# Output accumulation of the MLP phase: the residual add for the first tile of each early pair, shared among TensorE, ScalarE and VectorE

A Trainium2 kernel in raw Bass, reviewed for correctness before it was run.

## The reference

~~~python
import numpy as np
import jax
import jax.numpy as jnp
def _softmax(x, axis=-1):
    return jax.nn.softmax(x, axis=axis)
def _gelu(x):
    return jax.nn.gelu(x, approximate=True)
def _silu(x):
    return jax.nn.silu(x)
def _sigmoid(x):
    return jax.nn.sigmoid(x)
def _layernorm(x, axis=-1, eps=1e-05):
    m = jnp.mean(x, axis=axis, keepdims=True)
    v = jnp.var(x, axis=axis, keepdims=True)
    return (x - m) / jnp.sqrt(v + eps)
def _scatter_add(tgt, idx, src, axis=0):
    return tgt.at[idx].add(src)
def _segment_sum(src, seg, n):
    return jax.ops.segment_sum(src, seg, n)
kernel_name = 'mk_cond_resid_d1_seqx_r4_1c5ae6'
def setup_inputs(seed: int=0):
    np.random.seed(seed)
    _w = jnp.asarray
    def _rec_inputs():
        import jax
        import jax.numpy as jnp
        _rk = jax.random.key(seed)
        x = -5.13e-06 + 0.01765 * jax.random.normal(jax.random.fold_in(_rk, 1), (128, 64, 256), jnp.float32)
        _lenS = 64 - jax.random.randint(jax.random.fold_in(_rk, 7), (128,), 0, max(1, 64 // 4) + 1, jnp.int32)
        _lenS2 = 64 - jax.random.randint(jax.random.fold_in(_rk, 8), (128,), 0, max(1, 64 // 4) + 1, jnp.int32)
        cond_1024 = 0.0061147 + 1.02565 * jax.random.normal(jax.random.fold_in(_rk, 11), (128, 256), jnp.float32)
        return (x, cond_1024)
    x, cond_1024 = _rec_inputs()
    def _L0_cond_setup():
        import math
        import jax, jax.numpy as jnp
        import numpy as np
        EPS = 1e-07
        MAX_TANH_ARG = 1.0 - 1e-05
        def _norm(x):
            return jnp.sqrt(jnp.sum(x * x, axis=-1, keepdims=True)).clip(EPS)
        def logmap0(x):
            n = _norm(x)
            return jnp.arctanh(jnp.clip(n, EPS, MAX_TANH_ARG)) * x / n
        def expmap0(v):
            n = _norm(v)
            return jnp.tanh(n) * v / n
        def mobius_add(x, y):
            x2 = jnp.sum(x * x, -1, keepdims=True)
            y2 = jnp.sum(y * y, -1, keepdims=True)
            xy = jnp.sum(x * y, -1, keepdims=True)
            num = (1 + 2 * xy + y2) * x + (1 - x2) * y
            den = (1 + 2 * xy + x2 * y2).clip(EPS)
            return num / den
        def plin(x, w, b):
            return expmap0(logmap0(x) @ w + b)
        def layer_norm(x, eps=1e-06):
            m = x.mean(-1, keepdims=True)
            v = ((x - m) ** 2).mean(-1, keepdims=True)
            return (x - m) / jnp.sqrt(v + eps)
        def _beta(a, b):
            return math.exp(math.lgamma(a) + math.lgamma(b) - math.lgamma(a + b))
        D, H, FF = (256, 16, 1024)
        HD = D // H
        BETA_N = _beta(D / 2, 0.5)
        BETA_H = _beta(HD / 2, 0.5)
        def _to_heads(p):
            B, S, _ = p.shape
            t = logmap0(p).reshape(B, S, H, HD) * (BETA_H / BETA_N)
            return expmap0(jnp.transpose(t, (0, 2, 1, 3)))
        def _from_heads(ph):
            B, _, S, _ = ph.shape
            t = logmap0(ph) * (BETA_N / BETA_H)
            t = jnp.transpose(t, (0, 2, 1, 3)).reshape(B, S, D)
            return expmap0(t)
        key = jax.random.key(seed)
        ks = jax.random.split(key, 20)
        B, S = (4, 256)
        x = expmap0(0.02 * jax.random.normal(ks[0], (B, S, D), jnp.float32))
        t_emb = jax.random.normal(ks[1], (B, 1, D), jnp.float32)
        g = lambda k, sh: 0.02 * jax.random.normal(k, sh, jnp.float32)
        return {'x': x, 't_emb': t_emb, 'w_q': g(ks[2], (D, D)), 'b_q': jnp.zeros((D,), jnp.float32), 'w_k': g(ks[3], (D, D)), 'b_k': jnp.zeros((D,), jnp.float32), 'w_v': g(ks[4], (D, D)), 'b_v': jnp.zeros((D,), jnp.float32), 'w_o': g(ks[5], (D, D)), 'b_o': jnp.zeros((D,), jnp.float32), 'w_f1': g(ks[6], (D, FF)), 'b_f1': jnp.zeros((FF,), jnp.float32), 'w_f2': g(ks[7], (FF, D)), 'b_f2': jnp.zeros((D,), jnp.float32), 'w_ada': g(ks[8], (D, 6 * D)), 'b_ada': jnp.zeros((6 * D,), jnp.float32)}
    _L0_cond_all = _L0_cond_setup()
    _L0_cond_in = {k: v for k, v in _L0_cond_all.items() if k in ('w_q', 'b_q', 'w_k', 'b_k', 'w_v', 'b_v', 'w_o', 'b_o', 'w_f1', 'b_f1', 'w_f2', 'b_f2', 'w_ada', 'b_ada')}
    del _L0_cond_all
    return {'x': x, 'cond_1024': cond_1024, 'L0_cond_w_q': _L0_cond_in['w_q'], 'L0_cond_b_q': _L0_cond_in['b_q'], 'L0_cond_w_k': _L0_cond_in['w_k'], 'L0_cond_b_k': _L0_cond_in['b_k'], 'L0_cond_w_v': _L0_cond_in['w_v'], 'L0_cond_b_v': _L0_cond_in['b_v'], 'L0_cond_w_o': _L0_cond_in['w_o'], 'L0_cond_b_o': _L0_cond_in['b_o'], 'L0_cond_w_f1': _L0_cond_in['w_f1'], 'L0_cond_b_f1': _L0_cond_in['b_f1'], 'L0_cond_w_f2': _L0_cond_in['w_f2'], 'L0_cond_b_f2': _L0_cond_in['b_f2'], 'L0_cond_w_ada': _L0_cond_in['w_ada'], 'L0_cond_b_ada': _L0_cond_in['b_ada']}
def reference(x, cond_1024, L0_cond_w_q, L0_cond_b_q, L0_cond_w_k, L0_cond_b_k, L0_cond_w_v, L0_cond_b_v, L0_cond_w_o, L0_cond_b_o, L0_cond_w_f1, L0_cond_b_f1, L0_cond_w_f2, L0_cond_b_f2, L0_cond_w_ada, L0_cond_b_ada):
    import jax
    import jax.numpy as jnp
    def _L0_cond_ref(x, t_emb, w_q, b_q, w_k, b_k, w_v, b_v, w_o, b_o, w_f1, b_f1, w_f2, b_f2, w_ada, b_ada):
        import math
        import jax, jax.numpy as jnp
        import numpy as np
        EPS = 1e-07
        MAX_TANH_ARG = 1.0 - 1e-05
        def _norm(x):
            return jnp.sqrt(jnp.sum(x * x, axis=-1, keepdims=True)).clip(EPS)
        def logmap0(x):
            n = _norm(x)
            return jnp.arctanh(jnp.clip(n, EPS, MAX_TANH_ARG)) * x / n
        def expmap0(v):
            n = _norm(v)
            return jnp.tanh(n) * v / n
        def mobius_add(x, y):
            x2 = jnp.sum(x * x, -1, keepdims=True)
            y2 = jnp.sum(y * y, -1, keepdims=True)
            xy = jnp.sum(x * y, -1, keepdims=True)
            num = (1 + 2 * xy + y2) * x + (1 - x2) * y
            den = (1 + 2 * xy + x2 * y2).clip(EPS)
            return num / den
        def plin(x, w, b):
            return expmap0(logmap0(x) @ w + b)
        def layer_norm(x, eps=1e-06):
            m = x.mean(-1, keepdims=True)
            v = ((x - m) ** 2).mean(-1, keepdims=True)
            return (x - m) / jnp.sqrt(v + eps)
        def _beta(a, b):
            return math.exp(math.lgamma(a) + math.lgamma(b) - math.lgamma(a + b))
        D, H, FF = (256, 16, 1024)
        HD = D // H
        BETA_N = _beta(D / 2, 0.5)
        BETA_H = _beta(HD / 2, 0.5)
        def _to_heads(p):
            B, S, _ = p.shape
            t = logmap0(p).reshape(B, S, H, HD) * (BETA_H / BETA_N)
            return expmap0(jnp.transpose(t, (0, 2, 1, 3)))
        def _from_heads(ph):
            B, _, S, _ = ph.shape
            t = logmap0(ph) * (BETA_N / BETA_H)
            t = jnp.transpose(t, (0, 2, 1, 3)).reshape(B, S, D)
            return expmap0(t)
        ada = t_emb @ w_ada + b_ada
        sh_msa, sc_msa, g_msa, sh_mlp, sc_mlp, g_mlp = jnp.split(ada, 6, axis=-1)
        residual = x
        xn = layer_norm(logmap0(x))
        xm = expmap0(xn * (1 + sc_msa) + sh_msa)
        q = _to_heads(plin(xm, w_q, b_q))
        k = _to_heads(plin(xm, w_k, b_k))
        v = _to_heads(plin(xm, w_v, b_v))
        qt, kt, vt = (logmap0(q), logmap0(k), logmap0(v))
        scores = jnp.einsum('bhqd,bhkd->bhqk', qt, kt) / math.sqrt(HD)
        attn = jax.nn.softmax(scores, axis=-1)
        out_h = expmap0(jnp.einsum('bhqk,bhkd->bhqd', attn, vt))
        attn_out = plin(_from_heads(out_h), w_o, b_o)
        attn_t = g_msa * logmap0(attn_out)
        x = mobius_add(residual, expmap0(attn_t))
        residual = x
        xn = layer_norm(logmap0(x))
        xm = expmap0(xn * (1 + sc_mlp) + sh_mlp)
        ff = plin(plin(xm, w_f1, b_f1), w_f2, b_f2)
        ff_t = g_mlp * logmap0(ff)
        return mobius_add(residual, expmap0(ff_t))
    x = x + _L0_cond_ref(x, cond_1024[:, None, :], L0_cond_w_q, L0_cond_b_q, L0_cond_w_k, L0_cond_b_k, L0_cond_w_v, L0_cond_b_v, L0_cond_w_o, L0_cond_b_o, L0_cond_w_f1, L0_cond_b_f1, L0_cond_w_f2, L0_cond_b_f2, L0_cond_w_ada, L0_cond_b_ada)
    return x
_drawn_inputs = setup_inputs
def setup_inputs(seed=0):
    import zlib
    import numpy as np
    out = dict(_drawn_inputs(seed))
    spreads = {'L0_cond_b_q': (0.0, 0.8),
     'L0_cond_b_k': (0.0, 0.8),
     'L0_cond_b_v': (0.0, 0.1),
     'L0_cond_b_o': (0.0, 0.1),
     'L0_cond_b_f1': (0.0, 0.1),
     'L0_cond_b_f2': (0.0, 0.1),
     'L0_cond_b_ada': (0.0, 0.1)}
    factors = {'L0_cond_w_q': 7.81, 'L0_cond_w_k': 6.267}
    for name, (base, spread) in spreads.items():
        noise = np.random.default_rng([zlib.crc32(name.encode()), seed]).standard_normal(out[name].shape)
        drawn = base * np.exp(spread * noise) if base else spread * noise
        out[name] = jnp.asarray(drawn.astype(out[name].dtype))
    for name, factor in factors.items():
        out[name] = (out[name] * factor).astype(out[name].dtype)
    return out
~~~

## The kernel before

This version passed the check below.

Parts that the change does not touch are left out, as marked.

~~~python
import math
from contextlib import ExitStack
import numpy as np
import concourse.bass as bass
from concourse import mybir
F32 = mybir.dt.float32
BF16 = mybir.dt.bfloat16
F16 = mybir.dt.float16
ALU = mybir.AluOpType
ACT = mybir.ActivationFunctionType
AX = mybir.AxisListType
P = 128
EPS = 1e-7
EPS2 = 1e-14
LN_TINY = 1e-18
LN_EPS = 1e-6
MAX_ARG = float(np.float32(1.0 - 1e-5))
AM = 0.5 * math.log((1 + MAX_ARG) / (1 - MAX_ARG))
QK_UP = 64.0
SERIES_BELOW = 0.25
def _beta(a, b):
    return math.exp(math.lgamma(a) + math.lgamma(b) - math.lgamma(a + b))
# ... lines 23 to 26 left out
def build(nc, x, cond, w_q, b_q, w_k, b_k, w_v, b_v, w_o, b_o, w_f1, b_f1, w_f2, b_f2, w_ada, b_ada, out):
    B, S, D = x.shape
    FF = w_f1.shape[1]
    H = 16
    HD = D // H
    C = D // P
    FC = FF // P
    TB = P // S
    T = B // TB
    HALF = T // 2
    GROUP = 4
    RATIO = _beta(HD / 2, 0.5) / _beta(D / 2, 0.5)
    G = H // 2
    VW = HD + 1
    NF = 3 * H + 3
    SCALE = 1.0 / math.sqrt(HD)
    assert TB == 2 and C == 2 and H == 16 and HD == 16
    with ExitStack() as ctx:
        def sb(name, shape, dt=F32):
            return ctx.enter_context(nc.sbuf_tensor(name, shape, dt))
        def ps(name, shape):
            return ctx.enter_context(nc.psum_tensor(name, shape, F32))
        def sem(name):
            return ctx.enter_context(nc.semaphore(name))
        mod_dram = nc.dram_tensor("mod_rows", (B, 3 * D), F32).ap()
        mod2_dram = nc.dram_tensor("mod2_rows", (T // 2, TB, 2, 2 * D), F32).ap()
        gate2_dram = nc.dram_tensor("gate2_rows", (T // 2, TB, 2, D), F32).ap()
# ... lines 54 to 74 left out
        OUT_COLS = slice(P, P + D)
        NORM_COLS = slice(0, 4, 3)
# ... lines 77 to 168 left out
        p_s = ps("p_s", [P, 1024])
        s_bank = [p_s[:, 0:512], p_s[:, 512:1024], p_o[:, 0:512], p_o[:, 512:1024]]
        cond_in = sem("cond_in"); wada_in = sem("wada_in"); bada_in = sem("bada_in")
        w1_in = sem("w1_in"); w2_in = sem("w2_in"); b1_in = sem("b1_in")
# ... lines 173 to 195 left out
        oT_psum = sem("oT_psum"); oT_ready = sem("oT_ready")
        z_psum = sem("z_psum"); zg_ready = sem("zg_ready")
        xg_summed = sem("xg_summed"); z_squared = sem("z_squared"); zg_squared = sem("zg_squared")
        stats_kept = sem("stats_kept")
        late_step = sem("late_step"); late_asks = sem("late_asks"); late_answers = sem("late_answers"); late_made = sem("late_made")
        factors_made = sem("factors_made"); alpha_made = sem("alpha_made"); sums_made = sem("sums_made")
        moment_step = sem("moment_step")
        mod2_in = [sem(f"mod2_in{k}") for k in range(2)]
        gate2_in = [sem(f"gate2_in{k}") for k in range(2)]
        bias_cleared = sem("bias_cleared"); bo_part = sem("bo_part"); bo3_ready = sem("bo3_ready"); bias_part = sem("bias_part")
        xa_ready = sem("xa_ready"); x1_ready = sem("x1_ready"); ln2_half = sem("ln2_half")
        t2_ready = sem("t2_ready"); t2_squared = sem("t2_squared"); rt2_ready = sem("rt2_ready"); ct2_ready = sem("ct2_ready")
        t2s_ready = sem("t2s_ready"); t2T_psum = sem("t2T_psum"); t2T_ready = sem("t2T_ready")
        ff_psum = sem("ff_psum"); qf_ready = sem("qf_ready"); hh_ready = sem("hh_ready"); rh_ready = sem("rh_ready"); ch_ready = sem("ch_ready")
        ff_ready = sem("ff_ready"); fg_ready = sem("fg_ready")
        ff_squared = sem("ff_squared"); fg_squared = sem("fg_squared"); xf_summed = sem("xf_summed")
        rf_ready = sem("rf_ready"); fin_step = sem("fin_step"); fac_step = sem("fac_step"); th_ready = sem("th_ready")
        ina_ready = sem("ina_ready"); al2_ready = sem("al2_ready"); be2_ready = sem("be2_ready"); diag_ready = sem("diag_ready")
        be2_half = sem("be2_half"); out_psum = sem("out_psum"); out_ready = sem("out_ready"); out_stored = sem("out_stored"); tail_half = sem("tail_half"); tail_ready = sem("tail_ready")
        (MEAN, VAR, XX, R1, OMX, ALPHA, BETA, MEAN1, R2, XX1, OMX1, W0, W1_, W2_, W3, W4, W5, W6, W7, W8,
         W9, W10, W11, W12, W13, Y1, ZMEAN, ZVAR, COV, AA, AB2, BB) = range(32)
        VAR1 = Y0 = R1
        EARLY, LATE = slice(0, T - 2 * GROUP), slice(T - 2 * GROUP, T)
        cols = [slice(0, T)]
        def row(k):
            lo, hi = cols[0].start, cols[0].stop
            if k >= 26:
                return bn[:, :, :].rearrange("p t k -> p (t k)")[:, (k - 26) * T + lo:(k - 26) * T + hi]
            return arrays[:, k, lo:hi]
        x_t = x.rearrange("(t b) s d -> (b s) t d", b=TB)
        out_t = out.rearrange("(t b) s d -> (b s) t d", b=TB)
        def bcast(vec, n):
            return vec.rearrange("(a n) -> a n", a=1).broadcast_to([P, n])
        def mod_row(i, b, lo, hi):
            return mod_dram[bass.ds(TB * i + b, 1), lo:hi].broadcast_to([S, hi - lo])
        def pair_row(dram, i, b):
            row_ = dram[bass.ds(i, 1), b, :, :].rearrange("a j n -> a (j n)")
            return row_.broadcast_to([S, row_.shape[-1]])
        L_A, L_B, L_C, L_D, L_E, L_H, L_L, L_G = 0, 1, 2, 3, 4, 5, 6, 7
        FIRST = 8
        M_A, M_Q, M_B, M_N, M_P, M_F, M_D, M_O, M_S = 0, 1, 2, 6, 7, 8, 9, 10, 11
        TURN = 8
        TAIL = 3
        FIN_STEPS = 5
        FAC_STEPS = 12
        LAST_GROUP = HALF // GROUP - 1
        LATE_TANH, LATE_LN = 7, 20
        def run_slots(eng, slot, first, items, slots):
            for s in range(first):
                slot(s // 2, s % 2)
            with eng.Fori(first // 2, items // 2) as h:
                slot(h, 0)
                slot(h, 1)
            for s in range(items, slots):
                slot(s // 2, s % 2)
        def count(n):
            return min(n, T) if isinstance(n, int) else n
        def run_tiles(eng, slot):
            run_slots(eng, slot, FIRST, T, T + L_G)
        def run_pairs(eng, slot, last=M_O):
            for s in range(HALF + last):
                slot(s // TURN, s % TURN)
        def on(h, off, lag, items=T):
            return not isinstance(h, int) or 0 <= 2 * h + off - lag < items
        def at_start(h, off):
            return isinstance(h, int) and h == 0 and off == 0
        def last_tile(h, off, lag):
            return isinstance(h, int) and 2 * h + off - lag == T - 1
        def on2(h, off, lag):
            return not isinstance(h, int) or 0 <= TURN * h + off - lag < HALF
        def on_sum(h, off, lag):
            return not isinstance(h, int) or 0 <= TURN * h + off - lag < HALF - TAIL
        def group_at(h, off, lag):
            if (off - lag) % GROUP or not on2(h, off, lag):
                return None
            return (TURN // GROUP) * h + (off - lag) // GROUP
        def parity(off, lag):
            return ((off - lag) % TURN) // GROUP
        def boundary_stages(eng, step, tt, ts, stt, fused, reciprocal, ask, take, take_rsq):
            sm = lambda k: stats[:, cols[0], k]
# ... lines 276 to 282 left out
            def clipped_z():
                take_rsq(W4)
                ts(W4, W4, AM, ALU.mult, 1.0, ALU.min)
                tt(W5, W4, W4, ALU.mult)
                add(W0, row(W5), sm(3), ALU.mult)
# ... lines 288 to 356 left out
        def _(sp):
# ... lines 358 to 360 left out
            for k in range(8):
                n = T // 8
                sp.dma_start(x_all[:, n * k:n * k + n, :], x_t[:, n * k:n * k + n, :]).then_inc(x_in[k], 16)
            for k, (w, b) in enumerate(((w_q, b_q), (w_k, b_k), (w_v, b_v))):
                sp.dma_start(wqkv[:, :, k * D:k * D + D], w.rearrange("(c p) n -> p c n", p=P)).then_inc(wqkv_in, 16)
# ... lines 366 to 371 left out
            def slot(h, off):
# ... lines 373 to 377 left out
                if on(h, off, L_H):
# ... lines 379 to 382 left out
                    sp.sem_inc(rows_begun, 1)
                    sp.dma_start(qkTs[0 if last_tile(h, off, L_H) else k].rearrange("p a g n -> p (a g) n"),
                                 qk4s[k].rearrange("p a h r d -> p (a h r d)"), transpose=True).then_inc(qkT_in[k], 16)
                if on(h, off, L_H):
                    i, k = 2 * h + off - L_H, (off - L_H) % 2
# ... lines 388 to 391 left out
            def slot2(h, off):
                if on2(h, off, M_A):
                    i, k = TURN * h + off - M_A, (off - M_A) % 2
                    if i == 1:
                        sp.wait_ge(o_psum, T)
                    after(sp, t2_ready, 2 * (i - 1))
                    for b in range(TB):
                        sp.dma_start(mods2[k][S * b:S * b + S, :, :].rearrange("p j n -> p (j n)"),
                                     pair_row(mod2_dram, i, b)).then_inc(mod2_in[k], 16)
                if on2(h, off, M_Q):
                    i, k = TURN * h + off - M_Q, (off - M_Q) % 2
                    if i == 0:
                        sp.wait_ge(zg_ready, T)
                        sp.wait_ge(u_ready, T)
                    after(sp, fg_ready, 2 * (i - 1))
                    for b in range(TB):
                        sp.dma_start(gates2[k][S * b:S * b + S, :, :].rearrange("p j n -> p (j n)"),
                                     pair_row(gate2_dram, i, b)).then_inc(gate2_in[k], 16)
                if on2(h, off, M_S):
                    i = TURN * h + off - M_S
                    if on_sum(h, off, M_S):
                        sp.wait_ge(out_ready, i + 1)
                    else:
                        sp.wait_ge(tail_ready, 2 * (i - (HALF - TAIL)) + 2)
                    sp.dma_start(out_t[:, bass.ds(2 * i, 2), :], x_all[:, bass.ds(2 * i, 2), :]).then_inc(out_stored, 16)
            sp.wait_ge(ada_stored, 64)
            sp.wait_ge(t_ready, T)
            run_pairs(sp, slot2, M_S)
            sp.wait_ge(out_stored, 16 * HALF)
        @block.gpsimd
        def _(pool):
            pool.memset(ident[:, :], 0.0).then_inc(ident_made, 1)
            pool.wait_ge(ident_made, 1)
            pool.affine_select(out=ident[:, :], in_=ident[:, :], compare_op=ALU.not_equal, fill=1.0,
                               base=0, pattern=[[-1, P]], channel_multiplier=1).then_inc(ident_made, 1)
            pool.memset(c_fac[:, 0:2 * H], -0.5 * AM * QK_UP)
            pool.memset(c_fac[:, 2 * H:3 * H], -0.5 * AM / RATIO)
            pool.memset(c_fac[:, 3 * H:3 * H + 2], -0.5 * AM * RATIO * QK_UP)
            pool.memset(c_fac[:, 3 * H + 2:NF], -0.5 * AM)
            pool.memset(c_lim[:, 0:2], RATIO * QK_UP)
            pool.memset(c_lim[:, 2:3], 1.0)
# ... lines 433 to 489 left out
            def keep_stats(i, k):
                pool.wait_ge(z_squared, i + 1)
                pool.wait_ge(zg_squared, i + 1)
                pool.wait_ge(xg_summed, i + 1)
                pool.tensor_copy(stats[:, bass.ds(i, 1), :].rearrange("p a n -> p (a n)"), st[:, k, :]).then_inc(stats_kept, 1)
            def slot(h, off):
                if on(h, off, L_C):
# ... lines 497 to 515 left out
            def output_roots(g, q):
                pool.wait_ge(ff_squared, 2 * GROUP * g + 2 * GROUP)
                after(pool, fin_step, FIN_STEPS * (g - 1) + 1)
                pool.tensor_tensor(rf[:, :], fst[:, q, 0, :], c_mhalf[:, :], ALU.pow).then_inc(rf_ready, 1)
# ... lines 520 to 525 left out
            def scaled_sums(g, q):
                pool.wait_ge(th_ready, g + 1)
                pool.wait_ge(fin_step, FIN_STEPS * g + 5)
                pool.wait_ge(fg_squared, 2 * GROUP * g + 2 * GROUP)
                pool.wait_ge(xf_summed, 2 * GROUP * g + 2 * GROUP)
                f = lambda k: fin[:, k, :]
                fac_op(g, 0, pool.tensor_tensor(f(5), th[:, :], ina[:, :], ALU.mult))
# ... lines 533 to 710 left out
        def _(act):
# ... lines 712 to 714 left out
            for k in range(FC // 2):
                act.wait_ge(w1T_psum, k + 1)
                act.activation(w1T[:, 2 * k:2 * k + 2, :].rearrange("p c n -> p (c n)"),
                               s_bank[2 + k % 2][:, :], ACT.Copy).then_inc(w1T_made, 1)
            act.wait_ge(ada_psum, 1)
            act.activation(ada[:, 0:4 * D], p_qkv[:, :], ACT.Copy).then_inc(ada_made, 1)
            act.activation(ada[:, 4 * D:6 * D], p_oz[:, :], ACT.Copy).then_inc(ada_made, 1)
            act.wait_ge(ada_made, 2)
            act.dma_start(mod_dram[:, :], ada[:, 0:3 * D]).then_inc(mod_stored, 16)
# ... lines 724 to 745 left out
            act.wait_ge(ffw_psum, 1)
            act.activation(bb[:, :], p_t[:, 2:3], ACT.Copy).then_inc(ffw_made, 1)
            for m in range(C):
                act.activation(wff[:, m, OUT_COLS], p_s[:, m * 512:m * 512 + D], ACT.Copy).then_inc(ffw_made, 1)
                act.activation(wff[:, m, 3 * P * m:3 * P * m + P], s_bank[2 + m][:, m * P:m * P + P], ACT.Copy).then_inc(ffw_made, 1)
            act.activation(wff[:, 0, 3 * P:4 * P], s_bank[2][:, P:2 * P], ACT.Copy, scale=2.0).then_inc(ffw_made, 1)
            act.activation(bias_left[0:3, OUT_COLS], p_oz[0:3, 0:D], ACT.Copy).then_inc(ffw_made, 1)
            act.activation(bias_left[0:3, :].rearrange("p (b n) -> p b n", n=P)[:, NORM_COLS, :],
                           p_oz[0:3, D:2 * D].rearrange("p (b n) -> p b n", n=P), ACT.Copy, scale=2.0).then_inc(ffw_made, 1)
            def high_parts(i, k, half):
                act.wait_ge(qk_ready, 2 * i + 2)
                after(act, qkT_in[k], 16 * half)
                act.activation(qk4s[k][:, :, :, 0, :], qk[:, :].rearrange("p (a h d) -> p a h d", a=2, d=HD), ACT.Copy).then_inc(high_ready, 1)
            def evac_oT(i):
                act.wait_ge(oT_psum, i + 1)
                after(act, z_psum, i)
                act.activation(oT[:, :, :, :].rearrange("p e b s -> p b e s"), p_oz[:, 0:D].rearrange("p (b e s) -> p b e s", b=TB, e=2),
                               ACT.Copy).then_inc(oT_ready, 1)
            def evac_tT(i, k):
                act.wait_ge(tT_psum, i + 1)
                after(act, qkv_psum, i - 1)
                act.activation(tT[:, k, :, :].rearrange("p c n -> p (c n)"), p_t[:, 0:D], ACT.Copy).then_inc(tT_ready, 1)
            def square_u(i, k):
                act.wait_ge(u_ready, i + 1)
# ... lines 770 to 829 left out
            def scale_x(i, j):
# ... lines 831 to 833 left out
                after(act, x1_ready, n - 1)
                act.activation(xa[:, j, :], x_all[:, bass.ds(n, 1), :].rearrange("p a d -> p (a d)"), ACT.Copy,
                               scale=arrays[:, ALPHA, bass.ds(n, 1)]).then_inc(xa_ready, 1)
            act.wait_ge(alpha_made, 1)
            for j in range(2):
# ... lines 839 to 846 left out
            def clip_rows(i, j, k):
                act.wait_ge(ct2_ready, i + 1)
                after(act, qf_ready, 2 * (i - 1))
                after(act, t2T_psum, i - 1)
                act.activation(t2s[:, k, j, :], t2[:, k, j, :], ACT.Copy, scale=ct2[:, k, j:j + 1]).then_inc(t2s_ready, 1)
            def evac_t2T(i, k):
                act.wait_ge(t2T_psum, i + 1)
                after(act, ff_psum, 2 * (i - 1))
                act.activation(t2T[:, k, :, :, :].rearrange("p j c n -> p (j c n)"), p_t[:, :], ACT.Copy).then_inc(t2T_ready, 1)
            def square_ff(i, j, q, col):
                n = 2 * i + j
                act.wait_ge(ff_ready, n + 1)
                after(act, ff_squared, n - 1)
                act.activation(junk2[:, 1, j, :], ff[:, j, :], ACT.Square, accum_out=fst[:, q, 0, col + j:col + j + 1]).then_inc(ff_squared, 1)
            def square_fg(i, j, r, q, col):
                n = 2 * i + j
                act.wait_ge(fg_ready, n + 1)
                after(act, fg_squared, n - 1)
                act.activation(junk2[:, 2, j, :], fgs[r][:, j, :], ACT.Square, accum_out=fst[:, q, 1, col + j:col + j + 1]).then_inc(fg_squared, 1)
            def tanh_norm(g):
                act.wait_ge(fin_step, FIN_STEPS * g + 5)
                act.activation(th[:, :], fin[:, 4, :], ACT.Tanh).then_inc(th_ready, 1)
            def diagonals(i, j, k, q, col, g):
                if j == 0:
                    act.wait_ge(al2_ready, g + 1)
                    act.wait_ge(be2_ready, g + 1)
                    after(act, out_psum, i - 1)
                for n, fac2 in enumerate((al2, be2)):
                    act.activation(diags[k][j][n], ident[:, :], ACT.Copy, scale=fac2[:, q, col + j:col + j + 1]).then_inc(diag_ready, 1)
            def evac_out(i, k):
                act.wait_ge(out_psum, i + 1)
                act.activation(x_all[:, bass.ds(2 * i, 2), :].rearrange("p a d -> p (a d)"), s_bank[2 + k][:, :], ACT.Copy).then_inc(out_ready, 1)
            def slot2(h, off):
                slots = TURN * h + off
                if on2(h, off, M_A) and not at_start(h, off):
                    for j in range(2):
                        scale_x(slots - M_A, j)
                if on2(h, off, M_Q):
                    for j in range(2):
                        clip_rows(slots - M_Q, j, (off - M_Q) % 2)
                if on_sum(h, off, M_D):
                    diag_of = ((off - M_D) % 2, parity(off, M_D), 2 * ((off - M_D) % GROUP),
                               (TURN // GROUP) * h + (off - M_D) // GROUP)
                    diagonals(slots - M_D, 0, *diag_of)
                if on2(h, off, M_Q):
                    evac_t2T(slots - M_Q, (off - M_Q) % 2)
                if on_sum(h, off, M_D):
                    diagonals(slots - M_D, 1, *diag_of)
                if on_sum(h, off, M_O):
                    evac_out(slots - M_O, (off - M_O) % 2)
                if on2(h, off, M_A):
                    for j in range(2):
                        square_t2(slots - M_A, j, (off - M_A) % 2)
                if group_at(h, off, M_P) is not None:
                    tanh_norm(group_at(h, off, M_P))
                if slots == LATE_TANH:
# ... lines 903 to 910 left out
                if on2(h, off, M_B):
                    q, col = parity(off, M_B), 2 * ((off - M_B) % GROUP)
                    for j in range(2):
                        square_ff(slots - M_B, j, q, col)
                    for j in range(2):
                        square_fg(slots - M_B, j, (off - M_B) % TURN, q, col)
            act.preload_act_table_set("exp_and_others")
            act.wait_ge(factors_made, 1)
            run_pairs(act, slot2)
        @block.tensor
        def _(pe):
            pe.wait_ge(ident_made, 2)
            pe.wait_ge(cond_in, 16)
            for c in range(C):
                pe.transpose(p_t[:, c * P:c * P + P], condr[:, c * P:c * P + P], ident[:, :])
            pe.wait_ge(b1_in, 16)
            pe.transpose(p_t[:, D:D + FC], b1row, ident[0:FC, 0:FC]).then_inc(condT_psum, 1)
            pe.wait_ge(w1_in, 16)
            for k in range(FC // 2):
                after(pe, w1T_made, k - 1)
                for m in range(4):
                    fc, c = 2 * k + m // 2, m % 2
                    mm = pe.transpose(s_bank[2 + k % 2][:, m * P:m * P + P], w1[:, c, fc * P:fc * P + P], ident[:, :])
                mm.then_inc(w1T_psum, 1)
            pe.wait_ge(wada_in, 16)
# ... lines 936 to 1003 left out
            def attend(i, k):
# ... lines 1005 to 1008 left out
                for g in range(G):
                    for b in range(TB):
                        keys = slice(S * b, S * b + S)
                        for e in range(2):
                            col = 512 * b + g * VW
                            mm = pe.matmul(p_o[S * e:S * e + S, col:col + VW], pT[keys, e, g, :], v[keys, k, 2 * g + e, :],
                                           start=True, stop=True, skip_group_check=True)
                mm.then_inc(o_psum, 1)
            def slot(h, off):
                if isinstance(h, int) and 2 * h + off == 2:
                    pe.wait_ge(ffw_made, 8)
                if on(h, off, L_B):
# ... lines 1021 to 1035 left out
                if on(h, off, L_H):
                    scores(2 * h + off - L_H, qkTs[0 if last_tile(h, off, L_H) else (off - L_H) % 2])
                if on(h, off, L_L):
                    project_o(2 * h + off - L_L)
            run_tiles(pe, slot)
            def transpose_t2(i, k):
                pe.wait_ge(t2s_ready, 2 * i + 2)
                after(pe, t2T_ready, i)
                for m in range(4):
                    mm = pe.transpose(p_t[:, m * P:m * P + P], t2s[:, k, m // 2, (m % 2) * P:(m % 2) * P + P], ident[:, :])
                mm.then_inc(t2T_psum, 1)
            def inner_start(i, k):
                after(pe, qf_ready, 2 * (i - 1))
                after(pe, ff_ready, 2 * (i - 1))
                for j in range(2):
                    pe.matmul((p_qkv, p_s)[k][:, 512 * j:512 * j + 512], ones16[:, :], ff_bias[:, :], start=True, stop=False)
            def inner(i, j, k):
                pe.wait_ge(t2T_ready, i + 1)
                for c in range(C):
                    mm = pe.matmul((p_qkv, p_s)[k][:, 512 * j + c * P:512 * j + 512], t2T[:, k, j, c, :], wff[:, c, c * P:2 * D],
                                   start=False, stop=c == C - 1)
                mm.then_inc(ff_psum, 1)
            def add_up(i, j, k, r):
                pe.wait_ge(diag_ready, 4 * i + 2 * j + 2)
                if j == 0:
                    pe.wait_ge(fg_ready, 2 * i + 2)
                    after(pe, out_ready, i - 1)
                acc = s_bank[2 + k][:, j * D:j * D + D]
                xt, x1 = (big[:, bass.ds(2 * i + j, 1), :].rearrange("p a d -> p (a d)") for big in (x_all, g_all))
                pe.matmul(acc, ident[:, :], xt, start=True, stop=False)
                pe.matmul(acc, diags[k][j][0], x1, start=False, stop=False)
                mm = pe.matmul(acc, diags[k][j][1], fgs[r][:, j, :], start=False, stop=True)
                if j == 1:
                    mm.then_inc(out_psum, 1)
            def slot2(h, off):
                slots = TURN * h + off
                if on_sum(h, off, M_O):
                    add_up(slots - M_O, 0, (off - M_O) % 2, (off - M_O) % TURN)
                if on2(h, off, M_Q):
                    i, k = slots - M_Q, (off - M_Q) % 2
                    transpose_t2(i, k)
                if on_sum(h, off, M_O):
                    add_up(slots - M_O, 1, (off - M_O) % 2, (off - M_O) % TURN)
                if on2(h, off, M_Q):
                    inner_start(i, k)
                    for j in range(2):
                        inner(i, j, k)
            pe.wait_ge(ff_bias_made, 1)
            pe.wait_ge(factors_made, 1)
            run_pairs(pe, slot2)
        @block.vector
        def _(dve):
# ... lines 1088 to 1097 left out
            for k in range(8):
                dve.wait_ge(x_in[k], 16)
                with dve.Fori(n * k // 4, (n * k + n) // 4) as i:
                    for m in range(4):
                        dve.bn_stats(bn[:, bass.ds(4 * i + m, 1), :].rearrange("p a n -> p (a n)"),
                                     x_all[:, bass.ds(4 * i + m, 1), :].rearrange("p a d -> p (a d)")).then_inc(bn_done, 1)
            steps, asks = [0], [0]
            def step(ins):
# ... lines 1106 to 1110 left out
            def ts(dst, a, s1, f1_, s2=None, f2_=None):
                if f2_ is None:
                    step(dve.tensor_scalar(row(dst), row(a), s1, None, f1_))
                else:
                    step(dve.tensor_scalar(row(dst), row(a), s1, s2, f1_, f2_))
            def stt(dst, a, s1, b, f1_, f2_):
# ... lines 1117 to 1131 left out
            (moments_of_z, clipped_z, norm_of_z, sum_factors, squared_factors, norm_of_sum, log_map_argument, log_map_series,
             log_map_norm, scale_of_norm) = boundary_stages(dve, step, tt, ts, stt, fused, reciprocal, ask, take, take_rsq)
            def tile_of(big, i):
                return big[:, bass.ds(i, 1), :].rearrange("p a d -> p (a d)")
            def modulate(i, k, half):
# ... lines 1137 to 1182 left out
            def clip_t(i, k):
                dve.wait_ge(rt_ready, i + 1)
                after(dve, u_ready, i - 1)
                dve.tensor_scalar(ct[:, k:k + 1], rt[:, k:k + 1], AM, 1.0, ALU.mult, ALU.min).then_inc(ct_ready, 1)
            def project(i, k):
                dve.wait_ge(qkv_psum, i + 1)
# ... lines 1189 to 1210 left out
            def split_bo():
                dve.wait_ge(bias_cleared, 3)
                dve.tensor_scalar(not_first[:, 0:1], ident[:, 0:1], 1.0, None, ALU.subtract).then_inc(bo_part, 1)
                dve.wait_ge(bo_part, 1)
                dve.tensor_tensor(not_first[:, 1:2], not_first[:, 0:1], ident[:, 1:2], ALU.add).then_inc(bo_part, 1)
                dve.wait_ge(bo_part, 2)
                for n in range(2):
# ... lines 1218 to 1236 left out
            def limit(i):
                dve.wait_ge(roots_ready, i + 1)
                after(dve, fac_ready, i)
                dve.tensor_tensor(rlim[:, :], roots[:, 3 * H:NF], c_lim[:, :], ALU.min).then_inc(rlim_ready, 1)
            def factors(i):
                dve.wait_ge(rlim_ready, i + 1)
                after(dve, qk_ready, 2 * i)
                after(dve, v_ready, i)
                dve.tensor_tensor(fac[:, :].rearrange("p (a h) -> p a h", a=3),
                                  roots[:, 0:3 * H].rearrange("p (a h) -> p a h", a=3),
                                  rlim[:, :].unsqueeze(2).broadcast_to([P, 3, H]), ALU.min).then_inc(fac_ready, 1)
            def scale_qk(i, k):
                dve.wait_ge(fac_ready, i + 1)
# ... lines 1250 to 1340 left out
            def clip_t2(i, k):
                dve.wait_ge(rt2_ready, i + 1)
                after(dve, t2s_ready, 2 * (i - 1))
                dve.tensor_scalar(ct2[:, k, :], rt2[:, :], AM, 1.0, ALU.mult, ALU.min).then_inc(ct2_ready, 1)
            def inner_square(i, j, k):
                n = 2 * i + j
# ... lines 1347 to 1356 left out
            def inner_factors(i):
                dve.wait_ge(rh_ready, i + 1)
                after(dve, ff_ready, 2 * i)
                dve.tensor_scalar(ch[:, :], rh[:, :], AM, 1.0, ALU.mult, ALU.min).then_inc(ch_ready, 1)
            def mlp_output(i, j, k):
                n = 2 * i + j
# ... lines 1363 to 1373 left out
            def dot_x1(i, j, r, q, col):
                n = 2 * i + j
                dve.wait_ge(fg_ready, n + 1)
                after(dve, xf_summed, n - 1)
                dve.scalar_tensor_tensor(out=junk[:, j, :], in0=tile_of(g_all, n), scalar=1.0, in1=fgs[r][:, j, :],
                                         op0=ALU.mult, op1=ALU.mult, accum_out=fst[:, q, 2, col + j:col + j + 1]).then_inc(xf_summed, 1)
            def fin_op(g, k, ins):
                ins.then_inc(fin_step, 1)
                dve.wait_ge(fin_step, FIN_STEPS * g + (k + 1))
            def output_norms(g, q):
                dve.wait_ge(rf_ready, g + 1)
                dve.wait_ge(fg_squared, 2 * GROUP * g + 2 * GROUP)
                after(dve, th_ready, g)
                after(dve, ina_ready, g)
                after(dve, be2_ready, g)
                cf, f = fin[:, 0, :], lambda k: fin[:, k, :]
                fin_op(g, 0, dve.tensor_scalar(cf, rf[:, :], AM, 1.0, ALU.mult, ALU.min))
                fin_op(g, 1, dve.tensor_tensor(f(1), cf, cf, ALU.mult))
                fin_op(g, 2, dve.tensor_tensor(f(2), f(1), fst[:, q, 1, :], ALU.mult))
# ... lines 1393 to 1396 left out
            def output_factors(g, q):
                dve.wait_ge(th_ready, g + 1)
                after(dve, diag_ready, 4 * GROUP * (g - 1))
                cf, f = fin[:, 0, :], lambda k: fin[:, k, :]
                xx1, omx1 = (arrays[:, k, bass.ds(2 * GROUP * g, 2 * GROUP)] for k in (XX1, OMX1))
                dve.wait_ge(xf_summed, 2 * GROUP * g + 2 * GROUP)
                fin_op(g, 5, dve.tensor_tensor(f(5), th[:, :], ina[:, :], ALU.mult))
                fin_op(g, 6, dve.tensor_tensor(f(6), f(5), cf, ALU.mult))
# ... lines 1405 to 1410 left out
                fin_op(g, 12, dve.tensor_scalar(f(12), f(11), EPS, None, ALU.max))
                fin_op(g, 13, dve.reciprocal(f(13), f(12)))
                fin_op(g, 14, dve.scalar_tensor_tensor(out=f(14), in0=f(9), scalar=1.0, in1=f(8), op0=ALU.add, op1=ALU.add))
                dve.tensor_tensor(al2[:, q, :], f(14), f(13), ALU.mult).then_inc(al2_ready, 1)
                dve.tensor_tensor(f(5), omx1, kap, ALU.mult).then_inc(be2_half, 1)
                dve.wait_ge(be2_half, 1)
                dve.tensor_tensor(be2[:, q, :], f(5), f(13), ALU.mult).then_inc(be2_ready, 1)
            def tail_sums(i):
                dve.wait_ge(al2_ready, HALF // GROUP)
                dve.wait_ge(be2_ready, HALF // GROUP)
                q, r, col = (i // GROUP) % 2, i % TURN, 2 * (i % GROUP)
                for j in range(2):
                    n, half_sum = 2 * i + j, 2 * (i - (HALF - TAIL)) + j
                    dve.scalar_tensor_tensor(out=tile_of(g_all, n), in0=tile_of(g_all, n), scalar=al2[:, q, col + j:col + j + 1],
                                             in1=tile_of(x_all, n), op0=ALU.mult, op1=ALU.add).then_inc(tail_half, 1)
                    dve.wait_ge(tail_half, half_sum + 1)
                    dve.scalar_tensor_tensor(out=tile_of(x_all, n), in0=fgs[r][:, j, :], scalar=be2[:, q, col + j:col + j + 1],
                                             in1=tile_of(g_all, n), op0=ALU.mult, op1=ALU.add).then_inc(tail_ready, 1)
            def slot2(h, off):
                slots = TURN * h + off
                if on2(h, off, M_Q):
                    clip_t2(slots - M_Q, (off - M_Q) % 2)
                if on2(h, off, M_B):
                    i, k = slots - M_B, (off - M_B) % 2
                    for j in range(2):
                        inner_square(i, j, k)
                    inner_norm(i)
                if on2(h, off, M_A):
                    i, k = slots - M_A, (off - M_A) % 2
                    half = (TURN // 2) * h + (off - M_A) // 2
                    if 2 * i == LATE.start:
                        dve.wait_ge(late_made, 1)
                    for j in range(2):
                        if not at_start(h, off):
                            first_sum(i, j)
                    for j in range(2):
                        if not at_start(h, off):
                            scale_t2(i, j, k, half)
                    for j in range(2):
                        shift_t2(i, j, k)
                if group_at(h, off, M_P) is not None:
                    output_root(group_at(h, off, M_P))
                if on2(h, off, M_B):
                    i, k, r = slots - M_B, (off - M_B) % 2, (off - M_B) % TURN
                    half = (TURN // 2) * h + (off - M_B) // 2
                    q, col = parity(off, M_B), 2 * ((off - M_B) % GROUP)
                    inner_factors(i)
                    for j in range(2):
                        mlp_output(i, j, k)
                    for j in range(2):
                        gate_mlp(i, j, k, r, half)
                    for j in range(2):
                        dot_x1(i, j, r, q, col)
                if group_at(h, off, M_N) is not None:
                    output_norms(group_at(h, off, M_N), parity(off, M_N))
                if group_at(h, off, M_P) == LAST_GROUP:
                    output_factors(group_at(h, off, M_P), parity(off, M_P))
            run_pairs(dve, slot2)
            for i in range(HALF - TAIL, HALF):
                tail_sums(i)
_WEIGHTS = ["w_q", "b_q", "w_k", "b_k", "w_v", "b_v", "w_o", "b_o", "w_f1", "b_f1", "w_f2", "b_f2", "w_ada", "b_ada"]
_INS = ["x", "cond_1024"] + ["L0_cond_" + n for n in _WEIGHTS]
def kernel(**inputs):
    import concourse.bacc as bacc
    from concourse.bass_utils import run_bass_kernel_spmd
    nc = bacc.Bacc("TRN2", target_bir_lowering=False, num_devices=1)
    arrays, args = {}, []
    for name in _INS:
        a = np.ascontiguousarray(inputs[name])
        arrays[f"in_{name}"] = a
        args.append(nc.dram_tensor(f"in_{name}", a.shape, mybir.dt.from_np(a.dtype), kind="ExternalInput").ap())
    out = nc.dram_tensor("out", inputs["x"].shape, F32, kind="ExternalOutput").ap()
    build(nc, *args, out)
    r = run_bass_kernel_spmd(nc, [arrays], core_ids=[0])
    return r.results[0]["out"]
~~~

## The change

The final sum of each tile pair but the last three, x + al2·x1 + be2·fg, was built entirely in PSUM by three fp32 matmuls per tile and evacuated by ScalarE. For the first 24 pairs, the change drops the identity matmul that adds x to the pair's first tile. VectorE now adds x while it moves that half of the bank to `x_all`, and ScalarE evacuates only the second half. A new semaphore, `first_ready`, lets the PE reuse the bank and lets the store start.

~~~diff
--- before.py
+++ after.py
@@ -210,9 +210,9 @@
         ff_ready = sem("ff_ready"); fg_ready = sem("fg_ready")
         ff_squared = sem("ff_squared"); fg_squared = sem("fg_squared"); xf_summed = sem("xf_summed")
         rf_ready = sem("rf_ready"); fin_step = sem("fin_step"); fac_step = sem("fac_step"); th_ready = sem("th_ready")
         ina_ready = sem("ina_ready"); al2_ready = sem("al2_ready"); be2_ready = sem("be2_ready"); diag_ready = sem("diag_ready")
-        be2_half = sem("be2_half"); out_psum = sem("out_psum"); out_ready = sem("out_ready"); out_stored = sem("out_stored"); tail_half = sem("tail_half"); tail_ready = sem("tail_ready")
+        be2_half = sem("be2_half"); out_psum = sem("out_psum"); out_ready = sem("out_ready"); first_ready = sem("first_ready"); out_stored = sem("out_stored"); tail_half = sem("tail_half"); tail_ready = sem("tail_ready")
         (MEAN, VAR, XX, R1, OMX, ALPHA, BETA, MEAN1, R2, XX1, OMX1, W0, W1_, W2_, W3, W4, W5, W6, W7, W8,
          W9, W10, W11, W12, W13, Y1, ZMEAN, ZVAR, COV, AA, AB2, BB) = range(32)
         VAR1 = Y0 = R1
         EARLY, LATE = slice(0, T - 2 * GROUP), slice(T - 2 * GROUP, T)
@@ -235,8 +235,10 @@
         FIRST = 8
         M_A, M_Q, M_B, M_N, M_P, M_F, M_D, M_O, M_S = 0, 1, 2, 6, 7, 8, 9, 10, 11
         TURN = 8
         TAIL = 3
+        M_X = M_O
+        ADDED = HALF - 2 * GROUP
         FIN_STEPS = 5
         FAC_STEPS = 12
         LAST_GROUP = HALF // GROUP - 1
         LATE_TANH, LATE_LN = 7, 20
@@ -410,8 +412,9 @@
                 if on2(h, off, M_S):
                     i = TURN * h + off - M_S
                     if on_sum(h, off, M_S):
                         sp.wait_ge(out_ready, i + 1)
+                        sp.wait_ge(first_ready, min(i + 1, ADDED))
                     else:
                         sp.wait_ge(tail_ready, 2 * (i - (HALF - TAIL)) + 2)
                     sp.dma_start(out_t[:, bass.ds(2 * i, 2), :], x_all[:, bass.ds(2 * i, 2), :]).then_inc(out_stored, 16)
             sp.wait_ge(ada_stored, 64)
@@ -874,9 +877,14 @@
                 for n, fac2 in enumerate((al2, be2)):
                     act.activation(diags[k][j][n], ident[:, :], ACT.Copy, scale=fac2[:, q, col + j:col + j + 1]).then_inc(diag_ready, 1)
             def evac_out(i, k):
                 act.wait_ge(out_psum, i + 1)
-                act.activation(x_all[:, bass.ds(2 * i, 2), :].rearrange("p a d -> p (a d)"), s_bank[2 + k][:, :], ACT.Copy).then_inc(out_ready, 1)
+                if i < ADDED:
+                    act.activation(x_all[:, bass.ds(2 * i + 1, 1), :].rearrange("p a d -> p (a d)"), s_bank[2 + k][:, D:2 * D],
+                                   ACT.Copy).then_inc(out_ready, 1)
+                else:
+                    act.activation(x_all[:, bass.ds(2 * i, 2), :].rearrange("p a d -> p (a d)"), s_bank[2 + k][:, :],
+                                   ACT.Copy).then_inc(out_ready, 1)
             def slot2(h, off):
                 slots = TURN * h + off
                 if on2(h, off, M_A) and not at_start(h, off):
                     for j in range(2):
@@ -1059,12 +1067,15 @@
                 pe.wait_ge(diag_ready, 4 * i + 2 * j + 2)
                 if j == 0:
                     pe.wait_ge(fg_ready, 2 * i + 2)
                     after(pe, out_ready, i - 1)
+                    after(pe, first_ready, min(i - 1, ADDED))
                 acc = s_bank[2 + k][:, j * D:j * D + D]
                 xt, x1 = (big[:, bass.ds(2 * i + j, 1), :].rearrange("p a d -> p (a d)") for big in (x_all, g_all))
-                pe.matmul(acc, ident[:, :], xt, start=True, stop=False)
-                pe.matmul(acc, diags[k][j][0], x1, start=False, stop=False)
+                without_x = j == 0 and i < ADDED
+                if not without_x:
+                    pe.matmul(acc, ident[:, :], xt, start=True, stop=False)
+                pe.matmul(acc, diags[k][j][0], x1, start=without_x, stop=False)
                 mm = pe.matmul(acc, diags[k][j][1], fgs[r][:, j, :], start=False, stop=True)
                 if j == 1:
                     mm.then_inc(out_psum, 1)
             def slot2(h, off):
@@ -1425,8 +1436,14 @@
                                              in1=tile_of(x_all, n), op0=ALU.mult, op1=ALU.add).then_inc(tail_half, 1)
                     dve.wait_ge(tail_half, half_sum + 1)
                     dve.scalar_tensor_tensor(out=tile_of(x_all, n), in0=fgs[r][:, j, :], scalar=be2[:, q, col + j:col + j + 1],
                                              in1=tile_of(g_all, n), op0=ALU.mult, op1=ALU.add).then_inc(tail_ready, 1)
+            def add_first(h, off):
+                i, k = TURN * h + off - M_X, (off - M_X) % 2
+                if 0 <= i < ADDED:
+                    dve.wait_ge(out_psum, i + 1)
+                    dve.tensor_tensor(tile_of(x_all, 2 * i), s_bank[2 + k][:, 0:D], tile_of(x_all, 2 * i),
+                                      ALU.add).then_inc(first_ready, 1)
             def slot2(h, off):
                 slots = TURN * h + off
                 if on2(h, off, M_Q):
                     clip_t2(slots - M_Q, (off - M_Q) % 2)
@@ -1464,8 +1481,9 @@
                 if group_at(h, off, M_N) is not None:
                     output_norms(group_at(h, off, M_N), parity(off, M_N))
                 if group_at(h, off, M_P) == LAST_GROUP:
                     output_factors(group_at(h, off, M_P), parity(off, M_P))
+                add_first(h, off)
             run_pairs(dve, slot2)
             for i in range(HALF - TAIL, HALF):
                 tail_sums(i)
 _WEIGHTS = ["w_q", "b_q", "w_k", "b_k", "w_v", "b_v", "w_o", "b_o", "w_f1", "b_f1", "w_f2", "b_f2", "w_ada", "b_ada"]
~~~

## The check

The check is the build for the chip, then a run in the instruction-level simulator with its race detector on. The run must end, and the outputs must be finite and agree with the reference within bounds. The ways it can end:

A. it passes
B. a data race: two accesses to the same memory (SBUF, PSUM or DRAM) that nothing orders, a PSUM bank conflict among them
C. a semaphore race: a wait that different increments can meet, or an increment or clear that is not ordered with a wait and can change what the wait sees
D. deadlock or hang: instructions wait on each other for ever, whether the build finds the cycle, the simulator stops, or the run times out
E. NaN or inf turns up in an output or on the way
F. wrong values: finite, but they differ from the reference by more than the check allows
G. a read of memory that was never written or still holds another tile's data, or an access out of bounds
H. the build refuses the kernel: no space, an operand or instruction that the hardware rules do not allow, or a check of the builder such as low-precision accumulation
I. the chip stops the program with an error

## The review, before the run

Sizes: T = 64, HALF = 32, GROUP = 4, TAIL = 3, ADDED = 24, M_X = M_O = 10. `run_pairs` is a static Python loop, so `i`, `min(i + 1, ADDED)` and `if i < ADDED` are plain integers on every engine.

**PSUM bank `s_bank[2+k]`, the place that deserves the least trust.**
- The PE writes columns 0:256 and 256:512, and only the last matmul of j = 1 raises `out_psum`. Both readers wait on `out_psum` at `i + 1`, so neither overlaps that pair's PE writes.
- Pair i+2 reuses the bank after `after(pe, out_ready, i - 1)` and `after(pe, first_ready, min(i - 1, ADDED))`. For i = 2 both ask for 1, which is pair 0's ScalarE and VectorE reads. For i = 25 the new wait asks for 24, which is pair 23. Later pairs repeat 24, the final value.
- ScalarE's read of `[:, D:2*D]` and VectorE's read of `[:, 0:D]` are not ordered with each other. They fall in one 2 KiB bank on all partitions.
- The Trainium skill's PSUM page reports that overlapping ScalarE and VectorE reads of one bank and quadrant raise a collision on silicon, even at disjoint columns. A detector that models this would report B. One that needs a write in the pair, or overlapping bytes, stays quiet.
- The earlier phase offers weak evidence that the check tolerates it. z appears to stay in `p_oz` (there is no `z_ready`), and both its gating and its squaring need it. The squaring code is hidden, so this is inference.

**`x_all`.**
- For i < 24, VectorE reads and writes tile 2i in place, and ScalarE writes only tile 2i+1.
- The PE no longer reads tile 2i. It reads tile 2i+1 before `out_psum`.
- ScalarE's `scale_x` read of tile 2i precedes `xa_ready`, which should order it before VectorE's `first_sum`, ten slots before the add.
- The store waits on both `out_ready` at i+1 and `first_ready` at min(i+1, 24).
- Pairs 24 to 28 take the old path. Pairs 29 to 31 use `tail_sums`, which touches tiles 58 to 63 only.

**Counts.**
- `first_ready` rises only on VectorE, once for each i in 0..23, and its largest wait is 24.
- `out_ready` still rises once per pair in both branches of `evac_out`, 29 in all.
- `diag_ready` and `out_psum` counts are unchanged.

**Deadlock.**
- In slot s, VectorE waits at the end for pair s−10, which the PE produces in the same slot s.
- Between its two halves the PE runs `transpose_t2(s-1)`, which needs ScalarE's `clip_rows`. That needs `clip_t2`, VectorE's first work in slot s, so it is already issued.
- The diagonals for pair s−10 come from ScalarE's slot s−1. Their factors come from the group stages at slots 4g+6 to 4g+8.
- The PE's new wait in slot s needs VectorE's slot s−2. No cycle appears.
- `fgs` is indexed modulo 8. In slot s, `gate_mlp(s-2)` reuses the entry that `add_up(s-10)` reads, so VectorE should already depend on that matmul. That lasts until s = 33, i = 23, exactly where ADDED stops.

**Accumulation bits.**
- For j = 0 and i < 24, the al2 matmul carries `start=without_x`, which is True, and the be2 matmul adds to it.
- The later start for j = 1 clears the bank's bits after the j = 0 group has finished. Data stays intact, as before.

**Operands.**
- The `tensor_tensor` has one PSUM input, one SBUF input and an SBUF output, each [128, 256].
- Output and in1 are the same range with the same step, so the in-place add is safe.
- The k parity agrees on all three engines because M_X equals M_O.

**Numerics.** An fp32 vector add replaces an fp32 identity product. The sum is the same apart from rounding.

**Resources.** One more semaphore is taken. About 64 are visible, and the hidden declarations are unlikely to bring the total to the limit.

Only the read-against-read bank sharing stays open, and nothing shown says that the detector rejects it.

Chances: A 0.70, B 0.20, C 0.02, D 0.03, E 0.01, F 0.01, G 0.01, H 0.02, I 0.00.

Forecast: A.

## The result

The version failed with a data race.

~~~text
PsumBankConflict: PSUM bank conflict (core 0): DVE READ(p_o) and the earlier Activation READ(p_o) both use PSUM bank 1, partitions 0-31, and nothing orders them: the earlier instruction is Activation instruction #792 and engine DVE is only synchronized with Activation instructions through #786. Two engines may not access one 2048-byte PSUM bank within the same 32-partition quadrant at the same time, reads included and whether or not their bytes overlap (here partitions 0-127 on Activation and 0-127 on DVE): the bank is one single-ported RAM per partition and the hardware does not arbitrate. On trn2 the NEFF runs to completion and NRT reports TRAINIUM_NC_ERROR_TYPE_PSUM_COLLISION (NRT_EXEC_COMPLETED_WITH_ERR, code 1004), a colliding read can return corrupted data and a colliding Activation or DVE write is mostly dropped; measured for every pairing of a PE write, an Activation read or write and a DVE read or write in one block, clean across quadrants and across banks. Order the two with a semaphore wait, or put them on different banks. (neuron-cc's scheduler fences such pairs, in a pass concourse does not run; Tile serializes the accesses to each PSUM bank.)
Prior Instruction I-2280 : ACT Activation wait:S[out_psum]>=1 out=[dt.float32@x_all_set+256:[[16384, 128], [1, 256]]] in=[dt.float32@p_o_set+256:[[1024, 128], [1, 256]], 0, 1, 0] func=ActivationFunctionType.Copy  update:S[out_ready]++1
Current Instruction I-9756 : DVE TensorTensor wait:S[out_psum]>=1 out=[dt.float32@x_all_set:[[16384, 128], [1, 256]]] in=[dt.float32@p_o_set:[[1024, 128], [1, 256]], dt.float32@x_all_set:[[16384, 128], [1, 256]]] op=AluOpType.add  update:S[first_ready]++1
~~~

## The repair

A later version passed the same check. Against the failing version:

~~~diff
--- before.py
+++ after.py
@@ -1434,19 +1434,19 @@
                     n, half_sum = 2 * i + j, 2 * (i - (HALF - TAIL)) + j
                     dve.scalar_tensor_tensor(out=tile_of(g_all, n), in0=tile_of(g_all, n), scalar=al2[:, q, col + j:col + j + 1],
                                              in1=tile_of(x_all, n), op0=ALU.mult, op1=ALU.add).then_inc(tail_half, 1)
                     dve.wait_ge(tail_half, half_sum + 1)
                     dve.scalar_tensor_tensor(out=tile_of(x_all, n), in0=fgs[r][:, j, :], scalar=be2[:, q, col + j:col + j + 1],
                                              in1=tile_of(g_all, n), op0=ALU.mult, op1=ALU.add).then_inc(tail_ready, 1)
             def add_first(h, off):
                 i, k = TURN * h + off - M_X, (off - M_X) % 2
                 if 0 <= i < ADDED:
-                    dve.wait_ge(out_psum, i + 1)
+                    dve.wait_ge(out_ready, i + 1)
                     dve.tensor_tensor(tile_of(x_all, 2 * i), s_bank[2 + k][:, 0:D], tile_of(x_all, 2 * i),
                                       ALU.add).then_inc(first_ready, 1)
             def slot2(h, off):
                 slots = TURN * h + off
                 if on2(h, off, M_Q):
                     clip_t2(slots - M_Q, (off - M_Q) % 2)
                 if on2(h, off, M_B):
                     i, k = slots - M_B, (off - M_B) % 2
                     for j in range(2):
~~~

## Why

**The fault.** The change gives one PSUM bank two readers on two engines and orders neither read against the other. `evac_out` on ScalarE runs `act.wait_ge(out_psum, i + 1)` and, for `i < ADDED`, reads `s_bank[2 + k][:, D:2 * D]`. `add_first` on VectorE runs `dve.wait_ge(out_psum, i + 1)` and reads `s_bank[2 + k][:, 0:D]`.

With D = 256, the two halves are columns 0:256 and 256:512 of one fp32 bank, 512 × 4 = 2048 bytes, on all 128 partitions. The columns are disjoint, but the bank and the quadrants are the same. Before the change, ScalarE alone emptied this bank in the output sum.

**How the message arises.** Both printed instructions carry `wait:S[out_psum]>=1`. The value i + 1 = 1 gives i = 0, which is slot 10 (M_O = M_X = 10), with k = 0 and `s_bank[2]`, that is `p_o[:, 0:512]`. The printed operands agree: `p_o_set+256` on ScalarE and `p_o_set` on VectorE.

The shared wait orders each reader after the PE. It does not order one reader after the other.

The phrase "only synchronized with Activation instructions through #786" can be counted out.
- In PE's slot 10, `add_up` for pair 0, j = 1, raises `out_psum`. Before it in program order stands `transpose_t2` for pair 9, which waits for `t2s_ready` at 2·9 + 2 = 20. That is ScalarE's second `clip_rows` activation for pair 9.
- After that activation, ScalarE's slot 10 runs two diagonals for pair 1, `evac_t2T` for pair 9, two more diagonals, and then `evac_out(0)`.
- The evacuation is therefore the sixth activation after the last one VectorE is known to follow. 786 + 6 = 792, which fits the message if every activation takes one number.

By the message, nothing else waited on by VectorE up to that point covers the evacuation. In the code shown, `out_ready` is awaited by the PE and the store, not by VectorE.

**The repair.** One line changes: `dve.wait_ge(out_psum, i + 1)` becomes `dve.wait_ge(out_ready, i + 1)`. Both branches of `evac_out` raise `out_ready` once per pair, in pair order, on the evacuating activation itself. Value i + 1 therefore means that ScalarE has finished reading pair i's bank.

The order after the PE is kept, because `evac_out` itself waited for `out_psum` at i + 1.

The bank's next use is also closed. The matmuls of pair i + 2 wait for `first_ready` at i + 1 while i + 1 does not exceed ADDED, so ScalarE's next read of this bank follows VectorE's read. Adjacent pairs use the other bank through k.

This cures the fault rather than silencing the check: the two reads now happen one after the other. It adds no cycle. `evac_out` comes before the squares in ScalarE's slot, and `add_first` is the last work in VectorE's slot. The repaired version's passing run confirms that.

The rest of the change stays as it was: the split evacuation, `without_x`, the `first_ready` waits in the store and in `add_up`, and ADDED = 24. The split evacuation is what made the two readers; with their reads ordered, the version passed.

**Not settled.** The message reports one pair. The same lines serve pairs 1 to 23 unordered as well, but no report for them is shown. What the serialised reads cost in time is not shown.

## On a chip

Yes, where the two reads overlap in time: the Trainium skill's PSUM page measured ScalarE and VectorE reads of one bank and quadrant, at disjoint columns too, as ending with status 1004, with colliding readers mostly getting wrong data. Here that data would go into `x_all` and from there into the output. Whether these two reads would overlap on a chip is not run.

## The review in hindsight

The review found the exact pair, named it as the place deserving the least trust, and stated the rule from the skill page. It gave B 0.20 and chose A, so the cause was right and the letter wrong.

The first step that went wrong is "The earlier phase offers weak evidence that the check tolerates it. z appears to stay in `p_oz` (there is no `z_ready`)". It rests on a semaphore not seen, although part of the declarations is left out. It also assumes that sharing a bank means sharing it without order. Two engines may read one bank in turn behind a semaphore, and the code that would tell is not printed. An inference about unseen code outweighed a rule that covers this case word for word: "reads against reads included". The closing line, "nothing shown says that the detector rejects it", also passes over the check's own outcome B, which names "a PSUM bank conflict" among the races.

The visible lines were enough. Both readers wait only on `out_psum` at `i + 1`, and no wait on `out_ready` appears on VectorE. The old `evac_out` also showed this bank being emptied by one engine alone, so the accepted version was no precedent for two concurrent readers here.

The semaphore counts, bank reuse by the PE, the in-place add and the absence of a cycle were not contradicted by the runs.

## What to carry to other kernels

When a change splits the evacuation of one PSUM bank between ScalarE and VectorE and both read the same 32-partition quadrant, treat the two reads as a conflict even if their columns are disjoint. A common wait on the producer's semaphore does not order the consumers with each other. Make the second reader wait on the first reader's completion, or put the halves in different banks, and check that the next writer of each bank waits for all of its readers.
